# A change to a kernel

A Trainium2 kernel in raw Bass for eight cores. Each change is traced through the code before it is run; then its result is given, and at the end why.

## The inputs

From the reference program:

~~~python
kernel_name = 'mk_seq_postln_d1_jaxref_2048_823dc1'
def setup_inputs(seed: int = 0):
    np.random.seed(seed)
    _w = jnp.asarray
    def _L0_attn_setup():
        import jax, jax.numpy as jnp
        import numpy as np
        import math
        B, T, DIM, NH = (2, 2048, 2048, 16)
        HD = DIM // NH
        def rotate_half(x):
            h = x.shape[-1] // 2
            return jnp.concatenate([-x[..., h:], x[..., :h]], axis=-1)
        def rope_tables(t_len, rot_dim, base=10000.0, dtype=jnp.float32):
            inv_freq = 1.0 / base ** (jnp.arange(0, rot_dim, 2, dtype=dtype) / rot_dim)
            t = jnp.arange(t_len, dtype=dtype)
            ang = jnp.einsum('i,j->ij', t, inv_freq)
            return (jnp.sin(ang), jnp.cos(ang))
        def apply_rope(q, k, sin, cos):
            h = q.shape[-1] // 2
            q1, q2 = (q[..., :h], q[..., h:])
            k1, k2 = (k[..., :h], k[..., h:])
            sin = sin[None, None]
            cos = cos[None, None]
            q1r = q1 * cos + rotate_half(q1) * sin
            k1r = k1 * cos + rotate_half(k1) * sin
            return (jnp.concatenate([q1r, q2], axis=-1), jnp.concatenate([k1r, k2], axis=-1))
        key = jax.random.key(seed)
        ks = jax.random.split(key, 5)
        s = 1.0 / math.sqrt(DIM)
        return {'x': jax.random.normal(ks[0], (B, T, DIM), jnp.float32), 'wq': jax.random.normal(ks[1], (DIM, DIM), jnp.float32) * s, 'wk': jax.random.normal(ks[2], (DIM, DIM), jnp.float32) * s, 'wv': jax.random.normal(ks[3], (DIM, DIM), jnp.float32) * s, 'wo': jax.random.normal(ks[4], (DIM, DIM), jnp.float32) * s}
    _L0_attn_in = _L0_attn_setup()
    def _L0_ffn_setup():
        import jax, jax.numpy as jnp
        import numpy as np
        DIM = 2048
        HID = 5632
        ZERO_POINT = 128.0
        def _qlinear(x, wq, scale):
            W = (wq.astype(jnp.float32) - ZERO_POINT) * scale[:, None]
            return jnp.einsum('bsd,hd->bsh', x, W)
        key = jax.random.key(seed)
        ks = jax.random.split(key, 7)
        B, S = (4, 2048)
        sg = jax.random.uniform(ks[1], (HID,)) * (0.02 / np.sqrt(DIM)) + 0.0001
        su = jax.random.uniform(ks[3], (HID,)) * (0.02 / np.sqrt(DIM)) + 0.0001
        sd = jax.random.uniform(ks[5], (DIM,)) * (0.02 / np.sqrt(HID)) + 0.0001
        return {'x': jax.random.normal(ks[0], (B, S, DIM), dtype=jnp.float32), 'wq_gate': jax.random.randint(ks[2], (HID, DIM), 0, 256, dtype=jnp.int32), 's_gate': sg, 'wq_up': jax.random.randint(ks[4], (HID, DIM), 0, 256, dtype=jnp.int32), 's_up': su, 'wq_down': jax.random.randint(ks[6], (DIM, HID), 0, 256, dtype=jnp.int32), 's_down': sd}
    _L0_ffn_in = _L0_ffn_setup()
    _d = {
        "L0_attn_x": _L0_attn_in["x"],
        "L0_attn_wq": _L0_attn_in["wq"],
        "L0_attn_wk": _L0_attn_in["wk"],
        "L0_attn_wv": _L0_attn_in["wv"],
        "L0_attn_wo": _L0_attn_in["wo"],
        "L0_ffn_wq_gate": _L0_ffn_in["wq_gate"],
        "L0_ffn_s_gate": _L0_ffn_in["s_gate"],
        "L0_ffn_wq_up": _L0_ffn_in["wq_up"],
        "L0_ffn_s_up": _L0_ffn_in["s_up"],
        "L0_ffn_wq_down": _L0_ffn_in["wq_down"],
        "L0_ffn_s_down": _L0_ffn_in["s_down"],
    }
    _x0 = _d["L0_attn_x"]
    _d["L0_attn_x"] = jax.random.normal(jax.random.fold_in(jax.random.key(seed), 1), (8, 2048, 2048), dtype=_x0.dtype)
    del _x0
    return _d
~~~

## The kernel

This version passes the check below. Parts that the changes do not touch are left out, as marked.

~~~python
import math
import numpy as np
import ml_dtypes
import concourse.bass as bass
import concourse.mybir as mybir
from concourse.bass_utils import run_bass_kernel_spmd
F32 = mybir.dt.float32
BF16 = mybir.dt.bfloat16
I32 = mybir.dt.int32
AF = mybir.ActivationFunctionType
AL = mybir.AluOpType
bfdt = ml_dtypes.bfloat16
T = 2048
D = 2048
# ... lines 15 to 17 left out
NT = 16
NDI = 16
NHT = 44
# ... lines 21 to 26 stand in the diff
ARENA_F32_COLS = 53120
KB = 1024
OFF_XT = 0
OFF_WO = 64 * KB
OFF_QT = 96 * KB
# ... lines 32 to 41 left out
OFF_ACCB = 184 * KB
OFF_LROW = 186 * KB
OFF_RB = 190 * KB
OFF_YST = 194 * KB
NW = 5
# ... lines 47 to 64 stand in the diff
OFF_SU = OFF_C + 432
OFF_LQ = OFF_C + 624
# ... lines 67 to 77 left out
def build_program():
    nc = bass.Bass("TRN2", target_bir_lowering=False)
    x_h = nc.dram_tensor("x", [T, D], F32, kind="ExternalInput").ap()
    xT_h = nc.dram_tensor("xT", [D, T], F32, kind="ExternalInput").ap()
    wq_h = nc.dram_tensor("wq_c", [NH, 128, D], F32, kind="ExternalInput").ap()
# ... lines 83 to 90 stand in the diff
    sd_h = nc.dram_tensor("sd_b", [128, 2048], F32, kind="ExternalInput").ap()
    out_h = nc.dram_tensor("out", [T, D], F32, kind="ExternalOutput").ap()
    y_sp = nc.dram_tensor("y_sp", [NH, 128, T], BF16, kind="Internal").ap()
    rl_sp = nc.dram_tensor("rl_sp", [NM, 512], F32, kind="Internal").ap()
    x1f = nc.dram_tensor("x1f", [T, D], F32, kind="Internal").ap()
    x1b = nc.dram_tensor("x1b", [T, D], BF16, kind="Internal").ap()
    r_sp = nc.dram_tensor("r_sp", [T // 2, D], F32, kind="Internal").ap()
# ... lines 98 to 105 left out
    AB = nc.alloc_sbuf_tensor("AB", [128, ARENA_F32_COLS], F32)
    PS = nc.alloc_psum_tensor("PS", [128, 4096], F32)
    ps_ap = PS.ap()
    def f32(off_b, p, cols):
        return AB.ap()[0:p, off_b // 4: off_b // 4 + cols]
    def bf16(off_b, p, cols):
        return AB.ap()[0:p, off_b // 4: off_b // 4 + cols // 2].bitcast(BF16)
    def bank(b, n=1):
        return ps_ap[:, b * 512:(b + n) * 512]
    XT = bf16(OFF_XT, 128, NDI * 2048)
    QT = [bf16(OFF_QT + i * 4096, 128, 2048) for i in range(2)]
    KT = [bf16(OFF_KT + i * 4096, 128, 2048) for i in range(2)]
    V = [bf16(OFF_V + i * 4096, 128, 2048) for i in range(2)]
    VTS = bf16(OFF_VTS, 128, 2048)
    W = [bf16(OFF_W + i * 4096, 128, 2048) for i in range(NW)]
# ... lines 121 to 130 left out
    RB = [f32(OFF_RB + i * 2048, 128, 512) for i in range(2)]
    YST = [bf16(OFF_YST + i * 1024, 128, 512) for i in range(3)]
# ... lines 133 to 157 stand in the diff
    MV2 = [f32(OFF_MV2 + i * 64, 128, 16) for i in range(2)]
# ... lines 159 to 164 stand in the diff
    xt_ld = [sem(f"xt_ld{i}") for i in range(NDI)]
    w_ld = [sem(f"w_ld{i}") for i in range(NW)]
    wo_ld = [sem(f"wo_ld{i}") for i in range(NH)]
    pe_pro = sem("pe_pro"); pe_job = sem("pe_job"); pe_s = sem("pe_s"); pe_pv = sem("pe_pv"); pe_l = sem("pe_l")
    act_pro = sem("act_pro"); act_job = sem("act_job"); act_exp = sem("act_exp"); act_l = sem("act_l")
    dve_k0 = sem("dve_k0"); dve_rp = sem("dve_rp"); dve_rope = sem("dve_rope")
    dve_acc = sem("dve_acc"); dve_r = sem("dve_r"); dve_y = sem("dve_y")
    vt_ld = [sem(f"vt_ld{i}") for i in range(4)]
    lq_ld = [sem(f"lq_ld{i}") for i in range(2)]
    rl_st = [sem(f"rl_st{i}") for i in range(2)]
    rb_ld = [sem(f"rb_ld{i}") for i in range(2)]
# ... lines 176 to 183 stand in the diff
    act_sq = sem("act_sq"); act_no = sem("act_no")
# ... lines 185 to 197 stand in the diff
    def jobs_done_in(s):
        h, r = divmod(s, 32)
        if h >= NH - 1:
            return []
        return [j for j in range(12) if 6 * r <= 16 * j + 15 < 6 * r + 6]
# ... lines 203 to 208 stand in the diff
        @blk.sync
        def _(s_):
# ... lines 211 to 222 left out
            for s in range(NU + 9):
# ... lines 224 to 265 left out
                if s == 508:
# ... lines 267 to 272 stand in the diff
                    s_.dma_start(out=XRS[tt % 2], in_=x_h[(tt + 2) * 128:(tt + 3) * 128, :]).then_inc(x_ld[tt % 2], 16)
                if tt in (4, 8):
                    cq = 2 if tt == 4 else 3
                    s_.wait_ge(pe_o, tt)
                    for i in range(3):
                        s_.wait_ge(y_st[i], y_stored(60 + cq, i))
                    s_.dma_start(out=YTB[cq % 2].rearrange("p (h t) -> p h t", h=NH),
# ... lines 280 to 315 stand in the diff
            for t8 in range(8):
                if t8 >= 2:
                    s_.wait_ge(out_st[t8 % 2], 16 * (t8 // 2))
                s_.dma_start(out=T2[t8 % 2], in_=r_sp[t8 * 128:(t8 + 1) * 128, :]).then_inc(t2_ld[t8 % 2], 16)
                if t8 >= 1:
                    s_.wait_ge(dve_n2, t8)
# ... lines 322 to 330 stand in the diff
                s_.wait_ge(act_n2, tt + 1)
                s_.dma_start(out=out_h[(8 + tt) * 128:(9 + tt) * 128, 1024:2048], in_=R[tt][:, 1024:2048]).then_inc(out_st[3], 16)
            s_.wait_ge(out_st[0], 16 * 4)
            s_.wait_ge(out_st[1], 16 * 4)
# ... lines 335 to 337 left out
        def _(g):
# ... lines 339 to 344 left out
            for hh in range(1, NH):
                for t3 in range(3):
# ... lines 347 to 354 left out
                    src = (wq_h, wk_h, wv_h)[t3]
                    g.dma_start(out=W[wi % NW], in_=src[hh]).then_inc(w_ld[wi % NW], 16)
                if 2 <= hh < 10:
                    g.dma_start(out=WO[hh - 2], in_=wo_h[(hh - 2) * 128:(hh - 1) * 128, :]).then_inc(wo_ld[hh - 2], 16)
# ... lines 359 to 392 stand in the diff
            t.wait_ge(w_ld[1], 16)
            for di in range(NDI):
                t.wait_ge(xt_ld[di], 16)
                for wi in range(2):
                    for c in range(4):
                        mm = t.matmul(bank(4 * wi + c)[:, 0:512], W[wi][:, di * 128:(di + 1) * 128],
# ... lines 399 to 438 left out
            for s in range(NU):
# ... lines 440 to 445 left out
                if h < NH - 1:
                    for f in range(6 * r, 6 * r + 6):
                        j, di = divmod(f, 16)
                        G = 4 + 12 * h + j
# ... lines 450 to 472 left out
            for tt in range(NT):
# ... lines 474 to 483 left out
                for y in range(NH):
                    if tt == 0:
                        t.wait_ge(wo_ld[y], 16)
                    for c in range(4):
                        mm = t.matmul(bank((tt % 2) * 4 + c)[:, 0:512],
                                      YTB[cq % 2][:, y * 512 + (tt % 4) * 128:y * 512 + (tt % 4 + 1) * 128],
                                      WO[y][:, c * 512:(c + 1) * 512],
# ... lines 491 to 524 stand in the diff
                    g_tail = 7 if p == 7 else 10
# ... lines 526 to 532 stand in the diff
                            mm = down(p, h2, tt)
# ... lines 534 to 539 stand in the diff
                        mm.then_inc(pe_wd, 1)
                    t.wait_ge(dve_wq, p * NG + NG)
                    for tt in range(8):
                        for h2 in range(4 * g_tail, NHT):
                            mm = down(p, h2, tt)
                        mm.then_inc(pe_dn, 1)
        @blk.scalar
        def _(sc):
# ... lines 548 to 566 left out
            for s in range(NU):
# ... lines 568 to 570 left out
                for j in jobs_done_in(s):
                    G = 4 + 12 * h + j
# ... lines 573 to 584 left out
            sums_row(NM - 1)
            for tt in range(NT):
                q = tt % 2
# ... lines 588 to 609 stand in the diff
                sc.wait_ge(dve_ag2, 8 + tt + 1)
                sc.activation(SD2[1][:, tt:tt + 1], MV2[1][:, 2 * tt + 1:2 * tt + 2], AF.Sqrt,
                              bias=EPS, scale=1.0).then_inc(act_sq2, 1)
                sc.wait_ge(dve_m2, 1 + tt + 1)
                sc.activation(R[tt][:, 1024:2048], R[tt][:, 1024:2048], AF.Identity,
                              bias=NM2[1][:, tt:tt + 1], scale=RS2[1][:, tt:tt + 1]).then_inc(act_n2, 1)
        @blk.vector
        def _(v):
# ... lines 618 to 657 left out
            for s in range(NU):
# ... lines 659 to 684 left out
                if k == 7 and s >= 15:
# ... lines 686 to 741 stand in the diff
                    n = 8 * p + tt
                    v.wait_ge(pe_dn, n + 1)
                    if 1 <= p < 4:
                        v.wait_ge(r_st[tt], 16 * p)
                    v.tensor_tensor(residual(p, tt), bank(tt)[:, 0:512],
# ... lines 747 to 755 stand in the diff
                def aggregate(p, tt):
# ... lines 757 to 767 stand in the diff
                        if p * NG + gq + 3 < (th + 1) * 4 * NG:
                            wd_dequant(p * NG + gq + 3)
                        if dc >= 1 and gq < 2:
# ... lines 771 to 778 stand in the diff
            def finish_tile(tt):
                v.wait_ge(act_sq2, 1 + tt + 1)
# ... lines 781 to 793 left out
def _host_prep(inputs):
# ... lines 795 to 799 left out
    wg = np.asarray(inputs["L0_ffn_wq_gate"], dtype=np.int32)
    wu = np.asarray(inputs["L0_ffn_wq_up"], dtype=np.int32)
    wd = np.asarray(inputs["L0_ffn_wq_down"], dtype=np.int32)
    sg = np.asarray(inputs["L0_ffn_s_gate"], dtype=np.float32)
    su = np.asarray(inputs["L0_ffn_s_up"], dtype=np.float32)
    sd = np.asarray(inputs["L0_ffn_s_down"], dtype=np.float32)
# ... lines 806 to 815 stand in the diff
        "su_c": np.ascontiguousarray(su.reshape(NHT, 128).T),
        "sd_b": np.ascontiguousarray(np.tile(sd.reshape(1, 2048), (128, 1))),
# ... lines 818 to 830 left out
~~~

## The check

Each version is built for the chip and then run in the instruction-level simulator with its race detector on. The run must end, and the outputs must be finite and agree with the reference within bounds. A version can fail by a data race, a semaphore race, a deadlock, NaN or inf, wrong values, a read of memory that it has not written, or a refusal by the build. The simulator fills memory that was never written with NaN and refuses most reads of bytes that still belong to an earlier tile.

## Change 1, to the kernel above

~~~diff
--- before.py
+++ after.py
@@ -21,6 +21,10 @@
 NG = 11
 NM = 4 * NH
 NU = 8 * NM
+NQ = NHT // 2
+NB = 2 * NQ
+RAW_OF = ((0, 1, 2), (0, 2, 1))
+WD_OF = ((2, 1), (1, 2))
 C_SHIFT = 24.0
 ASCL = 1.0 / math.sqrt(HD)
 EPS = 1e-5
@@ -47,18 +51,24 @@
 NP = 8
 OFF_YTB = 0
 OFF_WOB = 32 * KB
-OFF_X1T = 96 * KB
-OFF_GU = 128 * KB
-OFF_X1O = (192 * KB, 152 * KB)
+OFF_XR = 96 * KB
+OFF_RAW = 128 * KB
+OFF_ROU = (152 * KB, 176 * KB, 184 * KB)
 OFF_XRS = 160 * KB
-OFF_ROU = 176 * KB
-OFF_HT = 0
-OFF_GS = 88 * KB
-OFF_R = 88 * KB
-OFF_WD = 152 * KB
+OFF_E1 = 0
+OFF_E7 = 8 * KB
+OFF_E6 = 16 * KB
+OFF_HT = 24 * KB
+OFF_HT2 = 152 * KB
+OFF_T2 = 152 * KB
+OFF_YZ = (168 * KB, 184 * KB)
+OFF_G = (182 * KB, 174 * KB)
+OFF_S = 176 * KB
+OFF_SUM = (198 * KB, 192 * KB)
 OFF_SD = 168 * KB
 OFF_RR = 176 * KB
 OFF_XC = 192 * KB
+OFF_R = (0, 8 * KB, 16 * KB, 96 * KB, 104 * KB, 112 * KB, 120 * KB, 128 * KB)
 OFF_C = 204 * KB
 OFF_ONB = OFF_C
 OFF_SG = OFF_C + 256
@@ -83,8 +93,8 @@
     wk_h = nc.dram_tensor("wk_c", [NH, 128, D], F32, kind="ExternalInput").ap()
     wv_h = nc.dram_tensor("wv_c", [NH, 128, D], F32, kind="ExternalInput").ap()
     wo_h = nc.dram_tensor("wo_T", [D, D], F32, kind="ExternalInput").ap()
-    wg_h = nc.dram_tensor("wg_c", [NHT, 128, 2048], I32, kind="ExternalInput").ap()
-    wu_h = nc.dram_tensor("wu_c", [NHT, 128, 2048], I32, kind="ExternalInput").ap()
+    wg_h = nc.dram_tensor("wg_c", [NQ, 128, 4096], I32, kind="ExternalInput").ap()
+    wu_h = nc.dram_tensor("wu_c", [NQ, 128, 4096], I32, kind="ExternalInput").ap()
     wd_h = nc.dram_tensor("wd_c", [4 * NG, 128, 2048], I32, kind="ExternalInput").ap()
     sg_h = nc.dram_tensor("sg_c", [128, NHT], F32, kind="ExternalInput").ap()
     su_h = nc.dram_tensor("su_c", [128, NHT], F32, kind="ExternalInput").ap()
@@ -133,25 +143,32 @@
     ONB = bf16(OFF_ONB, 128, 128)
     YTB = [bf16(OFF_YTB + i * 16 * KB, 128, NH * 512) for i in range(2)]
     WO = [bf16(OFF_WO + y * 4096 if y < 8 else OFF_WOB + (y - 8) * 4096, 128, 2048) for y in range(NH)]
-    X1T = bf16(OFF_X1T, 128, NDI * 1024)
+    XR = bf16(OFF_XR, 128, NDI * 1024)
     XRS = [f32(OFF_XRS + i * 8192, 128, 2048) for i in range(2)]
-    ROU = [f32(OFF_ROU + i * 8192, 128, 2048) for i in range(2)]
-    X1O = [f32(OFF_X1O[i], 128, 2048) for i in range(2)]
+    ROU = [f32(OFF_ROU[i], 128, 2048) for i in range(3)]
     BST = [f32(OFF_BST + i * 96, 128, 24) for i in range(2)]
     MV = [f32(OFF_MV + i * 8, 128, 2) for i in range(2)]
     SDV = [f32(OFF_SDV + i * 4, 128, 1) for i in range(2)]
     RS = [f32(OFF_RS + i * 4, 128, 1) for i in range(2)]
     NMR = [f32(OFF_NM + i * 4, 128, 1) for i in range(2)]
-    HT = bf16(OFF_HT, 128, NHT * 1024)
-    GW = [bf16(OFF_GU + i * 8192, 128, 2048) for i in range(3)]
-    UW = [bf16(OFF_GU + i * 8192 + 4096, 128, 2048) for i in range(3)]
-    GS = [f32(OFF_GS + i * 4096, 128, 1024) for i in range(2)]
-    WD = [bf16(OFF_WD + i * 4096, 128, 2048) for i in range(4)]
+    E1 = bf16(OFF_E1, 128, 4096)
+    E6 = bf16(OFF_E6, 128, 4096)
+    E7 = bf16(OFF_E7, 128, 4096)
+    HT = [bf16(OFF_HT + h * 2048 if h < 36 else OFF_HT2 + (h - 36) * 2048, 128, 1024) for h in range(NHT)]
+    RAW = [bf16(OFF_RAW + i * 8192, 128, 4096) for i in range(3)]
+    SUM = [[bf16(OFF_SUM[i] + k * 2048, 128, 1024) for k in range(3)] for i in range(2)]
+    SUMX = [HT[h] for h in (33, 34, 35)]
+    YZ = [f32(OFF_YZ[i], 128, 1536) for i in range(2)]
+    G12 = f32(OFF_G[0], 128, 512)
+    G21 = f32(OFF_G[1], 128, 512)
+    S2 = f32(OFF_S, 128, 512)
+    S5 = f32(OFF_S + 2048, 128, 512)
+    S1 = f32(OFF_S + 4096, 128, 512)
     SDB = f32(OFF_SD, 128, 2048)
     RR = [f32(OFF_RR + i * 2048, 128, 512) for i in range(8)]
-    T2 = [f32(OFF_RR + i * 8192, 128, 2048) for i in range(2)]
-    XC = [f32(OFF_XC + i * 2048, 128, 512) for i in range(4)]
-    R = [f32(OFF_R + i * 8192, 128, 2048) for i in range(8)]
+    T2 = [f32(OFF_T2 + i * 8192, 128, 2048) for i in range(2)]
+    XC = [f32(OFF_XC + i * 2048, 128, 512) for i in range(3)]
+    R = [f32(OFF_R[i], 128, 2048) for i in range(8)]
     SGC = f32(OFF_SG, 128, NHT)
     SUC = f32(OFF_SU, 128, NHT)
     BS2 = [f32(OFF_BS2 + i * 768, 128, 192) for i in range(2)]
@@ -159,6 +176,23 @@
     SD2 = [f32(OFF_SD2 + i * 32, 128, 8) for i in range(2)]
     RS2 = [f32(OFF_RS2 + i * 32, 128, 8) for i in range(2)]
     NM2 = [f32(OFF_NM2 + i * 32, 128, 8) for i in range(2)]
+    def xq(k, j, c0, n):
+        return XR.rearrange("p (d j t) -> p d j t", j=2, t=512)[:, 8 * k + c0:8 * k + c0 + n, j, :]
+    def eq(e, c0, n):
+        return e.rearrange("p (d t) -> p d t", t=512)[:, c0:c0 + n, :]
+    def sums(th, b):
+        return SUMX if (th, b) == (1, 1) else SUM[b % 2]
+    def raw(th, b):
+        return RAW[RAW_OF[th][b % 3]]
+    def wd(gi):
+        th = gi // (4 * NG)
+        return RAW[WD_OF[th][gi % 4 // 2]][:, gi % 2 * 2048:(gi % 2 + 1) * 2048]
+    def raw_count(th, b):
+        i = RAW_OF[th][b % 3]
+        n = b // 3 + 1
+        if th == 1:
+            n += len([c for c in range(NB) if RAW_OF[0][c % 3] == i])
+        return n
     def sem(name):
         return nc.alloc_semaphore(name)
     c_tab = sem("c_tab")
@@ -176,8 +210,8 @@
     y_st = [sem(f"y_st{i}") for i in range(3)]
     yt_ld = [sem(f"yt_ld{i}") for i in range(2)]
     x_ld = [sem(f"x_ld{i}") for i in range(2)]
-    x1f_st = [sem(f"x1f_st{i}") for i in range(2)]
-    x1b_st = [sem(f"x1b_st{i}") for i in range(2)]
+    x1f_st = [sem(f"x1f_st{i}") for i in range(3)]
+    x1b_st = [sem(f"x1b_st{i}") for i in range(3)]
     x1t_ld = [sem(f"x1t_ld{i}") for i in range(NDI)]
     pe_o = sem("pe_o")
     dve_ra = sem("dve_ra"); dve_st = sem("dve_st"); dve_ag = sem("dve_ag"); dve_rs = sem("dve_rs"); dve_nm = sem("dve_nm")
@@ -185,13 +219,14 @@
     gu_ld = [sem(f"gu_ld{i}") for i in range(3)]
     wd_ld = [sem(f"wd_ld{i}") for i in range(4)]
     sd_ld = sem("sd_ld")
-    xc_ld = [sem(f"xc_ld{i}") for i in range(4)]
+    xc_ld = [sem(f"xc_ld{i}") for i in range(3)]
     r_st = [sem(f"r_st{i}") for i in range(8)]
     t2_ld = [sem(f"t2_ld{i}") for i in range(2)]
     out_st = [sem(f"out_st{i}") for i in range(4)]
+    pool_t = sem("pool_t"); pool_v = sem("pool_v")
     pe_gu = sem("pe_gu"); pe_wd = sem("pe_wd"); pe_dn = sem("pe_dn")
-    act_sil = sem("act_sil"); act_sq2 = sem("act_sq2"); act_n2 = sem("act_n2")
-    dve_dq = sem("dve_dq"); dve_ht = sem("dve_ht"); dve_wq = sem("dve_wq"); dve_de = sem("dve_de"); dve_ad = sem("dve_ad")
+    act_s = sem("act_s"); act_sil = sem("act_sil"); act_sq2 = sem("act_sq2"); act_n2 = sem("act_n2")
+    dve_e = sem("dve_e"); dve_dq = sem("dve_dq"); dve_yz = sem("dve_yz"); dve_cc = sem("dve_cc"); dve_ht = sem("dve_ht"); dve_wq = sem("dve_wq"); dve_de = sem("dve_de"); dve_ad = sem("dve_ad")
     dve_s2 = sem("dve_s2"); dve_ag2 = sem("dve_ag2"); dve_r2 = sem("dve_r2"); dve_m2 = sem("dve_m2"); dve_n2 = sem("dve_n2")
     def job_at(s):
         return 4 + 12 * (s // 32) + (6 * (s % 32)) // 16
@@ -203,6 +238,8 @@
     def l_bank(m):
         s = 8 * m + 9
         return 7 - job_at(s) % 2 if s < 32 * (NH - 1) else 6 + m % 2
+    def x1_stored(tiles, i):
+        return 16 * len([t for t in range(tiles) if t % 3 == i])
     def y_stored(m, i):
         return 16 * len([q for q in range(m + 1) if q % 3 == i])
     with nc.Block() as blk:
@@ -267,6 +304,7 @@
                     s_.wait_ge(dve_rope, 5 + 2 * (NH - 1))
                     for tt in range(2):
                         s_.dma_start(out=XRS[tt], in_=x_h[tt * 128:(tt + 1) * 128, :]).then_inc(x_ld[tt], 16)
+            tr_order = [k * 8 + d for d in range(8) for k in range(2)]
             for tt in range(NT):
                 if tt + 2 < NT:
                     s_.wait_ge(dve_ra, tt + 1)
@@ -280,36 +318,37 @@
                                  in_=y_sp[:, :, cq * 512:(cq + 1) * 512].rearrange("h p t -> p h t")
                                  ).then_inc(yt_ld[cq % 2], 16)
                 s_.wait_ge(act_no, tt + 1)
-                s_.dma_start(out=x1f[tt * 128:(tt + 1) * 128, :], in_=X1O[tt % 2]).then_inc(x1f_st[tt % 2], 16)
+                s_.dma_start(out=x1f[tt * 128:(tt + 1) * 128, :], in_=ROU[tt % 3]).then_inc(x1f_st[tt % 3], 16)
                 if tt == 9:
-                    s_.wait_ge(x1b_st[0], 16 * 4)
-                    s_.wait_ge(x1b_st[1], 16 * 4)
+                    for i in range(3):
+                        s_.wait_ge(x1b_st[i], x1_stored(8, i))
                 if 9 <= tt <= 14:
-                    for di in range(3 * (tt - 9), min(3 * (tt - 9) + 3, NDI)):
-                        s_.dma_start_transpose(X1T[:, di * 1024:(di + 1) * 1024],
+                    for di in tr_order[3 * (tt - 9):3 * (tt - 9) + 3]:
+                        s_.dma_start_transpose(XR[:, di * 1024:(di + 1) * 1024],
                                                x1b[0:1024, di * 128:(di + 1) * 128]).then_inc(x1t_ld[di], 16)
-            s_.dma_start(out=SDB, in_=sd_h).then_inc(sd_ld, 16)
-            s_.wait_ge(x1f_st[0], 16 * 8)
-            s_.wait_ge(x1f_st[1], 16 * 8)
-            s_.wait_ge(x1b_st[0], 16 * 8)
-            s_.wait_ge(x1b_st[1], 16 * 8)
-            for n in range(4):
-                s_.dma_start(out=XC[n], in_=x1f[n * 128:(n + 1) * 128, 0:512]).then_inc(xc_ld[n], 16)
+            for i in range(3):
+                s_.wait_ge(x1f_st[i], x1_stored(NT, i))
+                s_.wait_ge(x1b_st[i], x1_stored(NT, i))
             def xc_load(n):
                 th, q = divmod(n, 32)
                 dc, tt = divmod(q, 8)
                 tg = th * 8 + tt
-                s_.dma_start(out=XC[n % 4], in_=x1f[tg * 128:(tg + 1) * 128, dc * 512:(dc + 1) * 512]
-                             ).then_inc(xc_ld[n % 4], 16)
-            s_.wait_ge(pe_gu, 2 * NHT)
-            for di in range(NDI):
-                s_.dma_start_transpose(X1T[:, di * 1024:(di + 1) * 1024],
+                s_.dma_start(out=XC[n % 3], in_=x1f[tg * 128:(tg + 1) * 128, dc * 512:(dc + 1) * 512]
+                             ).then_inc(xc_ld[n % 3], 16)
+            s_.wait_ge(pe_gu, 7 * NB)
+            for di in tr_order:
+                s_.dma_start_transpose(XR[:, di * 1024:(di + 1) * 1024],
                                        x1b[1024:2048, di * 128:(di + 1) * 128]).then_inc(x1t_ld[di], 16)
+            s_.wait_ge(dve_ht, 4 * NQ)
+            s_.dma_start(out=SDB, in_=sd_h).then_inc(sd_ld, 16)
+            for n in range(3):
+                xc_load(n)
             for n in range(32):
                 dc, tt = divmod(n, 8)
                 s_.wait_ge(dve_ad, n + 1)
                 s_.dma_start(out=r_sp[tt * 128:(tt + 1) * 128, dc * 512:(dc + 1) * 512], in_=RR[tt]).then_inc(r_st[tt], 16)
-                xc_load(n + 4)
+                if n + 3 < 32:
+                    xc_load(n + 3)
             for tt in range(8):
                 s_.wait_ge(r_st[tt], 16 * 4)
             s_.wait_ge(dve_s2, 32)
@@ -322,9 +361,14 @@
                     s_.dma_start(out=out_h[(t8 - 1) * 128:t8 * 128, :], in_=T2[(t8 - 1) % 2]).then_inc(out_st[(t8 - 1) % 2], 16)
             s_.wait_ge(dve_n2, 8)
             s_.dma_start(out=out_h[7 * 128:8 * 128, :], in_=T2[1]).then_inc(out_st[1], 16)
-            for n in range(32, 60):
+            s_.wait_ge(pe_gu, 14 * NB)
+            s_.wait_ge(dve_ht, 8 * NQ)
+            s_.dma_start(out=SDB, in_=sd_h).then_inc(sd_ld, 16)
+            for n in range(32, 35):
+                xc_load(n)
+            for n in range(32, 61):
                 s_.wait_ge(dve_ad, n + 1)
-                xc_load(n + 4)
+                xc_load(n + 3)
             for tt in range(8):
                 s_.wait_ge(dve_n2, 8 + tt + 1)
                 s_.dma_start(out=out_h[(8 + tt) * 128:(9 + tt) * 128, 0:1024], in_=R[tt][:, 0:1024]).then_inc(out_st[2], 16)
@@ -359,34 +403,51 @@
             g.wait_ge(pe_job, 184)
             for y in range(8, NH):
                 g.dma_start(out=WO[y], in_=wo_h[y * 128:(y + 1) * 128, :]).then_inc(wo_ld[y], 16)
-            def gu_load(i):
-                g.dma_start(out=GW[i % 3], in_=wg_h[i % NHT]).then_inc(gu_ld[i % 3], 16)
-                g.dma_start(out=UW[i % 3], in_=wu_h[i % NHT]).then_inc(gu_ld[i % 3], 16)
+            def raw_load(th, b):
+                src = (wg_h, wu_h)[b % 2]
+                g.dma_start(out=raw(th, b), in_=src[b // 2]).then_inc(gu_ld[RAW_OF[th][b % 3]], 16)
+            def wd_load(gi):
+                g.dma_start(out=wd(gi), in_=wd_h[gi % (4 * NG)]).then_inc(wd_ld[gi % 4], 16)
             for tt in range(NT):
                 g.wait_ge(act_no, tt + 1)
-                g.dma_start(out=x1b[tt * 128:(tt + 1) * 128, :], in_=X1O[tt % 2]).then_inc(x1b_st[tt % 2], 16)
+                g.dma_start(out=x1b[tt * 128:(tt + 1) * 128, :], in_=ROU[tt % 3]).then_inc(x1b_st[tt % 3], 16)
                 if tt == 2:
-                    for i in range(3):
-                        gu_load(i)
+                    for b in range(3):
+                        raw_load(0, b)
             for th in range(2):
-                for i in (range(3, NHT + 3) if th == 0 else range(NHT + 3, 2 * NHT)):
-                    g.wait_ge(pe_gu, 2 * (i - 3) + 2)
-                    gu_load(i)
-                    if i == th * NHT + 30:
-                        if th == 0:
-                            g.wait_ge(x1f_st[1], 16 * 8)
-                            g.wait_ge(x1b_st[1], 16 * 8)
-                        else:
-                            g.wait_ge(pe_dn, 32)
-                        for gi in range(th * 4 * NG, th * 4 * NG + 4):
-                            g.dma_start(out=WD[gi % 4], in_=wd_h[gi % (4 * NG)]).then_inc(wd_ld[gi % 4], 16)
+                for b in range(NB):
+                    n = th * NB + b
+                    if 3 <= b + 2 < NB:
+                        g.wait_ge(pe_gu, 7 * n)
+                        raw_load(th, b + 2)
+                    elif th == 1 and b == 0:
+                        g.wait_ge(pe_dn, 32)
+                        raw_load(1, 2)
+                    elif b == NB - 2:
+                        g.wait_ge(pe_gu, 7 * n)
+                        wd_load(4 * NG * th)
+                        wd_load(4 * NG * th + 1)
+                    g.wait_ge(act_s, 3 * n + 2)
+                    g.tensor_tensor(S2, S2, S5, AL.add).then_inc(pool_t, 1)
+                    g.wait_ge(dve_yz, n + 1)
+                    g.wait_ge(act_s, 3 * n + 3)
+                    g.tensor_tensor(YZ[b % 2][:, 1024:1536], YZ[b % 2][:, 0:512], S1, AL.add).then_inc(pool_v, 1)
+                g.wait_ge(pe_gu, 7 * NB * (th + 1))
+                wd_load(4 * NG * th + 2)
+                wd_load(4 * NG * th + 3)
                 for gi in range(th * 4 * NG + 4, (th + 1) * 4 * NG):
                     po, go = divmod(gi - 4, NG)
                     if go == NG - 1:
                         g.wait_ge(pe_dn, 8 * (po + 1))
                     else:
                         g.wait_ge(pe_wd, (NG - 1) * po + go + 1)
-                    g.dma_start(out=WD[gi % 4], in_=wd_h[gi % (4 * NG)]).then_inc(wd_ld[gi % 4], 16)
+                    wd_load(gi)
+                    if gi == 36:
+                        g.wait_ge(pe_gu, 7 * (NB - 1))
+                        raw_load(1, 0)
+                if th == 0:
+                    g.wait_ge(pe_wd, 3 * (NG - 1) + 9)
+                    raw_load(1, 1)
         @blk.tensor
         def _(t):
             t.wait_ge(w_ld[0], 16)
@@ -491,34 +552,67 @@
                                       start=(y == 0), stop=(y == NH - 1))
                 mm.then_inc(pe_o, 1)
             for th in range(2):
-                for ht in range(NHT):
-                    i = th * NHT + ht
-                    par = i % 2
-                    t.wait_ge(dve_dq, i + 1)
-                    if i < 2:
-                        t.wait_ge(dve_ra, 15 + i)
-                    elif ht < 2:
-                        t.wait_ge(dve_de, 28 + 4 * ht)
+                for b in range(NB):
+                    n = th * NB + b
+                    first = th == 0 and b < 2
+                    base = 4 * (b % 2)
+                    rw, sm = raw(th, b), sums(th, b)
+                    t.wait_ge(dve_dq, 5 * n + 5)
+                    if first:
+                        t.wait_ge(dve_ra, 15 + b)
+                    elif b < 2:
+                        t.wait_ge(dve_de, 28 + 4 * b)
                     else:
-                        t.wait_ge(dve_ht, i - 1)
-                    for di in range(NDI):
-                        if ht == 0:
+                        t.wait_ge(dve_cc, n - 1)
+                        if b % 2 == 0:
+                            t.wait_ge(act_sil, 4 * (n // 2))
+                        else:
+                            t.wait_ge(dve_ht, 4 * (n // 2))
+                    for di in range(8):
+                        if b == 0:
                             t.wait_ge(x1t_ld[di], 16 * (th + 1))
-                        for c in range(2):
-                            mm = t.matmul(bank(par * 4 + c)[:, 0:512], GW[i % 3][:, di * 128:(di + 1) * 128],
-                                          X1T[:, di * 1024 + c * 512:di * 1024 + (c + 1) * 512],
-                                          start=(di == 0), stop=(di == NDI - 1))
+                        mm = t.matmul(bank(base)[:, 0:512], sm[0][:, di * 128:(di + 1) * 128],
+                                      XR[:, di * 1024:di * 1024 + 512], start=(di == 0), stop=(di == 7))
                     mm.then_inc(pe_gu, 1)
-                    for di in range(NDI):
-                        for c in range(2):
-                            mm = t.matmul(bank(par * 4 + 2 + c)[:, 0:512], UW[i % 3][:, di * 128:(di + 1) * 128],
-                                          X1T[:, di * 1024 + c * 512:di * 1024 + (c + 1) * 512],
-                                          start=(di == 0), stop=(di == NDI - 1))
+                    for di in range(8):
+                        if b == 0:
+                            t.wait_ge(x1t_ld[8 + di], 16 * (th + 1))
+                        mm = t.matmul(bank(base + 1)[:, 0:512], sm[1][:, di * 128:(di + 1) * 128],
+                                      XR[:, (8 + di) * 1024 + 512:(9 + di) * 1024], start=(di == 0), stop=(di == 7))
+                    mm.then_inc(pe_gu, 1)
+                    if b == 0:
+                        t.wait_ge(dve_e, 10 * th + 4)
+                    for di in range(8):
+                        mm = t.matmul(bank(base + 2)[:, 0:512], sm[2][:, di * 128:(di + 1) * 128],
+                                      E1[:, di * 512:(di + 1) * 512], start=(di == 0), stop=(di == 7))
+                    mm.then_inc(pe_gu, 1)
+                    if b == 0:
+                        t.wait_ge(dve_e, 10 * th + 6)
+                    t.wait_ge(act_s, 3 * n + 1)
+                    for di in range(8):
+                        mm = t.matmul(bank(base)[:, 0:512], rw[:, 2048 + di * 128:2048 + (di + 1) * 128],
+                                      XR[:, (8 + di) * 1024:(8 + di) * 1024 + 512], start=False, stop=(di == 7), skip_group_check=True)
+                    mm.then_inc(pe_gu, 1)
+                    if b == 0:
+                        t.wait_ge(dve_e, 10 * th + 10)
+                    t.wait_ge(act_s, 3 * n + 2)
+                    for di in range(8):
+                        mm = t.matmul(bank(base + 1)[:, 0:512], rw[:, 3072 + di * 128:3072 + (di + 1) * 128],
+                                      XR[:, di * 1024 + 512:(di + 1) * 1024], start=False, stop=(di == 7), skip_group_check=True)
+                    mm.then_inc(pe_gu, 1)
+                    t.wait_ge(act_s, 3 * n + 3)
+                    for di in range(8):
+                        mm = t.matmul(bank(base + 2)[:, 0:512], rw[:, 1024 + di * 128:1024 + (di + 1) * 128],
+                                      E6[:, di * 512:(di + 1) * 512], start=False, stop=(di == 7), skip_group_check=True)
+                    mm.then_inc(pe_gu, 1)
+                    for di in range(8):
+                        mm = t.matmul(bank(base + 3)[:, 0:512], rw[:, di * 128:(di + 1) * 128],
+                                      E7[:, di * 512:(di + 1) * 512], start=(di == 0), stop=(di == 7))
                     mm.then_inc(pe_gu, 1)
                 def down(p, h2, tt):
                     gi = p * NG + h2 // 4
-                    return t.matmul(bank(tt)[:, 0:512], HT[:, h2 * 1024 + tt * 128:h2 * 1024 + (tt + 1) * 128],
-                                    WD[gi % 4][:, (h2 % 4) * 512:(h2 % 4 + 1) * 512],
+                    return t.matmul(bank(tt)[:, 0:512], HT[h2][:, tt * 128:(tt + 1) * 128],
+                                    wd(gi)[:, (h2 % 4) * 512:(h2 % 4 + 1) * 512],
                                     start=(h2 == 0), stop=(h2 == NHT - 1))
                 for dc in range(4):
                     p = th * 4 + dc
@@ -526,7 +620,9 @@
                     t.wait_ge(dve_wq, p * NG + 1)
                     for tt in range(8):
                         if dc == 0:
-                            t.wait_ge(dve_ht, NHT * (th + 1) - (1 if tt < 4 else 0))
+                            t.wait_ge(act_sil, 4 * NQ * (th + 1))
+                            t.wait_ge(dve_cc, NB * (th + 1) - (1 if tt < 4 else 0))
+                            t.wait_ge(dve_ht, 4 * NQ * (th + 1) - (4 if tt < 4 else 2))
                         else:
                             t.wait_ge(dve_de, 8 * (p - 1) + tt + 1)
                         for h2 in range(4):
@@ -534,6 +630,8 @@
                     mm.then_inc(pe_wd, 1)
                     for gq in range(1, g_tail):
                         t.wait_ge(dve_wq, p * NG + gq + 1)
+                        if dc == 0 and gq == 5:
+                            t.wait_ge(dve_ht, 4 * NQ * (th + 1))
                         for h2 in range(4 * gq, 4 * gq + 4):
                             for tt in range(8):
                                 mm = down(p, h2, tt)
@@ -588,22 +686,42 @@
                 sc.wait_ge(dve_ag, tt + 1)
                 sc.activation(SDV[q], MV[q][:, 1:2], AF.Sqrt, bias=EPS, scale=1.0).then_inc(act_sq, 1)
                 sc.wait_ge(dve_nm, tt + 1)
-                if tt == 0:
-                    for i in range(3):
-                        sc.wait_ge(y_st[i], y_stored(NM - 1, i))
-                if tt >= 2:
-                    sc.wait_ge(x1f_st[q], 16 * (tt // 2))
-                    sc.wait_ge(x1b_st[q], 16 * (tt // 2))
-                sc.activation(X1O[q], ROU[q], AF.Identity, bias=NMR[q], scale=RS[q]).then_inc(act_no, 1)
+                sc.activation(ROU[tt % 3], ROU[tt % 3], AF.Identity, bias=NMR[q], scale=RS[q]).then_inc(act_no, 1)
+            def product_copy(n, k, dst, col):
+                sc.wait_ge(pe_gu, 7 * n + k)
+                if n >= 1:
+                    if k == 1:
+                        sc.wait_ge(dve_yz, n)
+                    elif k == 2:
+                        sc.wait_ge(pool_t, n)
+                    else:
+                        sc.wait_ge(pool_v, n)
+                sc.copy(dst, bank(4 * (n % 2) + col)[:, 0:512]).then_inc(act_s, 1)
+            sc.wait_ge(x1f_st[1], x1_stored(14, 1))
+            sc.wait_ge(x1b_st[1], x1_stored(14, 1))
             for th in range(2):
-                for ht in range(NHT):
-                    i = th * NHT + ht
-                    sc.wait_ge(pe_gu, 2 * i + 1)
-                    if i >= 2:
-                        sc.wait_ge(dve_ht, i - 1)
-                    sc.activation(GS[i % 2], bank((i % 2) * 4, 2)[:, 0:1024], AF.Silu,
-                                  bias=0.0, scale=SGC[:, ht:ht + 1]).then_inc(act_sil, 1)
-                    if th == 1 and ht == 2:
+                for q in range(NQ):
+                    n = th * NB + 2 * q
+                    ht0, ht1 = q, q + NQ
+                    product_copy(n, 1, S2, 0)
+                    product_copy(n, 2, S5, 1)
+                    product_copy(n, 3, S1, 2)
+                    sc.wait_ge(dve_yz, n + 1)
+                    if n >= 2:
+                        sc.wait_ge(dve_ht, 2 * n - 2)
+                    sc.activation(G21, bank(0)[:, 0:512], AF.Silu, bias=0.0,
+                                  scale=SGC[:, ht1:ht1 + 1]).then_inc(act_sil, 1)
+                    sc.activation(G12, bank(1)[:, 0:512], AF.Silu, bias=0.0,
+                                  scale=SGC[:, ht0:ht0 + 1]).then_inc(act_sil, 1)
+                    product_copy(n + 1, 1, S2, 0)
+                    sc.wait_ge(dve_cc, n + 1)
+                    sc.activation(YZ[0][:, 512:1024], YZ[0][:, 512:1024], AF.Silu, bias=0.0,
+                                  scale=SGC[:, ht1:ht1 + 1]).then_inc(act_sil, 1)
+                    sc.activation(YZ[0][:, 1024:1536], YZ[0][:, 1024:1536], AF.Silu, bias=0.0,
+                                  scale=SGC[:, ht0:ht0 + 1]).then_inc(act_sil, 1)
+                    product_copy(n + 1, 2, S5, 1)
+                    product_copy(n + 1, 3, S1, 2)
+                    if th == 1 and q == 1:
                         sc.wait_ge(dve_ag2, 8)
                         sc.activation(SD2[0], MV2[0][:, 1:16:2], AF.Sqrt, bias=EPS, scale=1.0).then_inc(act_sq2, 1)
             for tt in range(8):
@@ -686,56 +804,121 @@
                     y_scale((s - 15) // 8)
             recip(NM - 1)
             y_scale(NM - 1)
-            def gu_dequant(i):
-                v.wait_ge(gu_ld[i % 3], 32 * (i // 3 + 1))
-                v.tensor_scalar(GW[i % 3], GW[i % 3], -128.0, None, AL.add)
-                v.tensor_scalar(UW[i % 3], UW[i % 3], -128.0, None, AL.add).then_inc(dve_dq, 1)
+            def w_sums(th, b):
+                n = th * NB + b
+                rw, sm = raw(th, b), sums(th, b)
+                v.wait_ge(gu_ld[RAW_OF[th][b % 3]], 16 * raw_count(th, b))
+                v.tensor_scalar(rw, rw, -128.0, None, AL.add).then_inc(dve_dq, 1)
+                if (th, b) == (1, 1):
+                    v.wait_ge(pe_wd, 3 * (NG - 1) + 9)
+                elif n >= 2:
+                    v.wait_ge(pe_gu, 7 * (n - 1))
+                v.wait_ge(dve_dq, 5 * n + 1)
+                v.tensor_tensor(sm[0], rw[:, 1024:2048], rw[:, 2048:3072], AL.add).then_inc(dve_dq, 1)
+                v.tensor_tensor(sm[1], rw[:, 0:1024], rw[:, 3072:4096], AL.add).then_inc(dve_dq, 1)
+                v.tensor_tensor(sm[2], rw[:, 3072:4096], rw[:, 2048:3072], AL.add).then_inc(dve_dq, 1)
+                v.wait_ge(dve_dq, 5 * n + 4)
+                v.tensor_tensor(rw[:, 0:2048], rw[:, 0:2048], rw[:, 2048:4096], AL.subtract).then_inc(dve_dq, 1)
             def wd_dequant(gi):
                 v.wait_ge(wd_ld[gi % 4], 16 * (gi // 4 + 1))
-                v.tensor_scalar(WD[gi % 4], WD[gi % 4], -128.0, None, AL.add).then_inc(dve_wq, 1)
+                v.tensor_scalar(wd(gi), wd(gi), -128.0, None, AL.add).then_inc(dve_wq, 1)
+            def e_sums_a(th, c0):
+                for di in range(c0, c0 + 4):
+                    v.wait_ge(x1t_ld[di], 16 * (th + 1))
+                    v.wait_ge(x1t_ld[8 + di], 16 * (th + 1))
+                v.tensor_tensor(eq(E1, c0, 4), xq(0, 0, c0, 4), xq(1, 1, c0, 4), AL.add).then_inc(dve_e, 1)
+                v.tensor_tensor(eq(E7, c0, 4), xq(1, 0, c0, 4), xq(1, 1, c0, 4), AL.add).then_inc(dve_e, 1)
+                v.wait_ge(dve_e, 10 * th + 2 + 3 * c0 // 4)
+                v.tensor_tensor(xq(1, 0, c0, 4), xq(1, 0, c0, 4), xq(0, 0, c0, 4), AL.subtract).then_inc(dve_e, 1)
+            def e_sums_b(th):
+                for c0 in (0, 4):
+                    v.tensor_tensor(eq(E6, c0, 4), xq(0, 0, c0, 4), xq(0, 1, c0, 4), AL.add).then_inc(dve_e, 1)
+                v.wait_ge(dve_e, 10 * th + 8)
+                for c0 in (0, 4):
+                    v.tensor_tensor(xq(0, 1, c0, 4), xq(0, 1, c0, 4), xq(1, 1, c0, 4), AL.subtract).then_inc(dve_e, 1)
             for tt in range(NT):
                 q = tt % 2
                 v.wait_ge(pe_o, tt + 1)
                 v.wait_ge(x_ld[q], 16 * (tt // 2 + 1))
-                if tt >= 2:
-                    v.wait_ge(act_no, tt - 1)
-                v.tensor_tensor(ROU[q], bank(q * 4, 4)[:, 0:2048], XRS[q], AL.add).then_inc(dve_ra, 1)
+                if tt >= 3:
+                    v.wait_ge(x1f_st[tt % 3], x1_stored(tt, tt % 3))
+                    v.wait_ge(x1b_st[tt % 3], x1_stored(tt, tt % 3))
+                v.tensor_tensor(ROU[tt % 3], bank(q * 4, 4)[:, 0:2048], XRS[q], AL.add).then_inc(dve_ra, 1)
+                if tt == 15:
+                    e_sums_b(0)
                 v.wait_ge(dve_ra, tt + 1)
                 for c in range(4):
-                    v.bn_stats(BST[q][:, 6 * c:6 * c + 6], ROU[q][:, c * 512:(c + 1) * 512]).then_inc(dve_st, 1)
+                    v.bn_stats(BST[q][:, 6 * c:6 * c + 6], ROU[tt % 3][:, c * 512:(c + 1) * 512]).then_inc(dve_st, 1)
                 v.wait_ge(dve_st, 4 * (tt + 1))
                 v.bn_aggr(MV[q], BST[q]).then_inc(dve_ag, 1)
                 v.wait_ge(act_sq, tt + 1)
                 v.reciprocal(RS[q], SDV[q]).then_inc(dve_rs, 1)
                 v.wait_ge(dve_rs, tt + 1)
                 v.scalar_tensor_tensor(NMR[q], MV[q][:, 0:1], -1.0, RS[q], AL.mult, AL.mult).then_inc(dve_nm, 1)
+                if tt == 12:
+                    for i in range(3):
+                        v.wait_ge(y_st[i], y_stored(NM - 1, i))
+                    w_sums(0, 0)
                 if tt == 13:
-                    gu_dequant(0)
-                    gu_dequant(1)
+                    w_sums(0, 1)
+                    e_sums_a(0, 0)
+                if tt == 14:
+                    e_sums_a(0, 4)
             for th in range(2):
-                for ht in range(NHT):
-                    i = th * NHT + ht
-                    v.wait_ge(act_sil, i + 1)
-                    v.wait_ge(pe_gu, 2 * i + 2)
-                    v.scalar_tensor_tensor(HT[:, ht * 1024:(ht + 1) * 1024], bank((i % 2) * 4 + 2, 2)[:, 0:1024],
-                                           SUC[:, ht:ht + 1], GS[i % 2], AL.mult, AL.mult).then_inc(dve_ht, 1)
-                    if ht + 2 < NHT:
-                        gu_dequant(i + 2)
-                    if th == 1 and ht == 3:
+                for b in range(NB):
+                    n = th * NB + b
+                    q = b // 2
+                    ht0, ht1 = q, q + NQ
+                    base = 4 * (b % 2)
+                    yz = YZ[b % 2]
+                    if 1 <= b < NB - 1:
+                        w_sums(th, b + 1)
+                    if th == 0 and b == 1:
+                        v.wait_ge(x1f_st[2], x1_stored(15, 2))
+                        v.wait_ge(x1b_st[2], x1_stored(15, 2))
+                    if th == 0 and b == 28:
+                        v.wait_ge(x1f_st[0], x1_stored(NT, 0))
+                        v.wait_ge(x1b_st[0], x1_stored(NT, 0))
+                    if th == 1 and b == 28:
+                        v.wait_ge(out_st[0], 16 * 4)
+                        v.wait_ge(out_st[1], 16 * 4)
+                    v.wait_ge(pe_gu, 7 * n + 5)
+                    v.wait_ge(pool_t, n + 1)
+                    v.tensor_tensor(yz[:, 0:1024].rearrange("p (k t) -> p k t", k=2),
+                                    bank(base, 2).rearrange("p (k t) -> p k t", k=2),
+                                    S2.unsqueeze(1).to_broadcast([128, 2, 512]), AL.subtract).then_inc(dve_yz, 1)
+                    if b % 2 == 1:
+                        v.wait_ge(act_sil, 2 * n)
+                        v.scalar_tensor_tensor(HT[ht0][:, 512:1024], bank(5)[:, 0:512], SUC[:, ht0:ht0 + 1], G12,
+                                               AL.mult, AL.mult).then_inc(dve_ht, 1)
+                        v.scalar_tensor_tensor(HT[ht1][:, 0:512], bank(4)[:, 0:512], SUC[:, ht1:ht1 + 1], G21,
+                                               AL.mult, AL.mult).then_inc(dve_ht, 1)
+                    v.wait_ge(pe_gu, 7 * n + 7)
+                    v.wait_ge(pool_v, n + 1)
+                    v.wait_ge(dve_yz, n + 1)
+                    v.tensor_tensor(yz[:, 512:1536], bank(base + 2, 2)[:, 0:1024], yz[:, 512:1536],
+                                    AL.add).then_inc(dve_cc, 1)
+                    if b % 2 == 1:
+                        v.wait_ge(act_sil, 2 * n + 2)
+                        v.wait_ge(dve_cc, n + 1)
+                        v.scalar_tensor_tensor(HT[ht1][:, 512:1024], yz[:, 512:1024], SUC[:, ht1:ht1 + 1],
+                                               YZ[0][:, 512:1024], AL.mult, AL.mult).then_inc(dve_ht, 1)
+                        v.scalar_tensor_tensor(HT[ht0][:, 0:512], yz[:, 1024:1536], SUC[:, ht0:ht0 + 1],
+                                               YZ[0][:, 1024:1536], AL.mult, AL.mult).then_inc(dve_ht, 1)
+                    if th == 1 and b == 3:
                         v.wait_ge(act_sq2, 1)
                         v.reciprocal(RS2[0], SD2[0]).then_inc(dve_r2, 1)
                         v.wait_ge(dve_r2, 1)
                         v.scalar_tensor_tensor(NM2[0], MV2[0][:, 0:16:2], -1.0, RS2[0], AL.mult, AL.mult
                                                ).then_inc(dve_m2, 1)
                         v.wait_ge(dve_m2, 1)
-                    if th == 1 and 5 <= ht < 21 and ht % 2 == 1:
-                        t8 = (ht - 5) // 2
+                    if th == 1 and 4 <= b < 20 and b % 2 == 0:
+                        t8 = (b - 4) // 2
                         v.wait_ge(t2_ld[t8 % 2], 16 * (t8 // 2 + 1))
                         v.tensor_scalar(T2[t8 % 2], T2[t8 % 2], RS2[0][:, t8:t8 + 1], NM2[0][:, t8:t8 + 1],
                                         AL.mult, AL.add).then_inc(dve_n2, 1)
-                    if ht == 40:
-                        for gi in range(th * 4 * NG, th * 4 * NG + 3):
-                            wd_dequant(gi)
+                for gi in range(th * 4 * NG, th * 4 * NG + 3):
+                    wd_dequant(gi)
                 def residual(p, tt):
                     return RR[tt] if p < 4 else R[tt][:, (p % 4) * 512:(p % 4 + 1) * 512]
                 def evict(p, tt):
@@ -747,9 +930,9 @@
                                     SDB[:, (p % 4) * 512:(p % 4 + 1) * 512], AL.mult).then_inc(dve_de, 1)
                 def add_stats(p, tt):
                     n = 8 * p + tt
-                    v.wait_ge(xc_ld[n % 4], 16 * (n // 4 + 1))
+                    v.wait_ge(xc_ld[n % 3], 16 * (n // 3 + 1))
                     v.wait_ge(dve_de, n + 1)
-                    v.tensor_tensor(residual(p, tt), residual(p, tt), XC[n % 4], AL.add).then_inc(dve_ad, 1)
+                    v.tensor_tensor(residual(p, tt), residual(p, tt), XC[n % 3], AL.add).then_inc(dve_ad, 1)
                     v.wait_ge(dve_ad, n + 1)
                     o = tt * 24 + (p % 4) * 6
                     v.bn_stats(BS2[p // 4][:, o:o + 6], residual(p, tt)).then_inc(dve_s2, 1)
@@ -757,11 +940,16 @@
                     v.wait_ge(dve_s2, 8 * p + tt + 1)
                     v.bn_aggr(MV2[p // 4][:, 2 * tt:2 * tt + 2], BS2[p // 4][:, tt * 24:tt * 24 + 24]
                               ).then_inc(dve_ag2, 1)
-                if th == 0:
-                    v.wait_ge(sd_ld, 16)
+                v.wait_ge(sd_ld, 16 * (th + 1))
                 for dc in range(4):
                     p = th * 4 + dc
                     for gq in range(NG):
+                        if p == 2 and gq in (4, 6):
+                            e_sums_a(1, 2 * gq - 8)
+                        if p == 2 and gq == 8:
+                            e_sums_b(1)
+                        if p == 3 and gq == 8:
+                            w_sums(1, 0)
                         if gq == 10 and p < 7:
                             for tt in range(8):
                                 evict(p, tt)
@@ -771,8 +959,7 @@
                             for tt in range(4 * gq, 4 * gq + 4):
                                 add_stats(p - 1, tt)
                     if p == 3:
-                        gu_dequant(NHT)
-                        gu_dequant(NHT + 1)
+                        w_sums(1, 1)
                         for tt in range(8):
                             add_stats(3, tt)
                             aggregate(3, tt)
@@ -806,10 +993,15 @@
     def wblk(w, n):
         return np.ascontiguousarray(
             w.T.reshape(NDI, 128, n, 128).transpose(2, 1, 0, 3).reshape(n, 128, D))
+    def wpair(w):
+        b = wblk(w, NHT)
+        lo, hi = b[:NQ], b[NQ:]
+        return np.ascontiguousarray(np.concatenate(
+            [lo[:, :, 1024:], hi[:, :, :1024], hi[:, :, 1024:], lo[:, :, :1024]], axis=2))
     shared = {
         "wq_c": wblk(wq, NH), "wk_c": wblk(wk, NH), "wv_c": wblk(wv, NH),
         "wo_T": np.ascontiguousarray(wo.T),
-        "wg_c": wblk(wg, NHT), "wu_c": wblk(wu, NHT),
+        "wg_c": wpair(wg), "wu_c": wpair(wu),
         "wd_c": np.ascontiguousarray(
             wd.T.reshape(NG, 4, 128, 4, 512).transpose(3, 0, 2, 1, 4).reshape(4 * NG, 128, 2048)),
         "sg_c": np.ascontiguousarray(sg.reshape(NHT, 128).T),
~~~

### Trace

1. The diff, in order.
- Constants: `NQ=22`, `NB=44`, slot maps `RAW_OF` and `WD_OF`, and new byte offsets.
- Host layout: `wg_h`, `wu_h` become [22,128,4096], packed by `wpair`.
- Views: `XR`, three `ROU`, `E1/E6/E7`, a split `HT`, `RAW`, `SUM`, `YZ`, `G12/G21`, `S2/S5/S1`, three `XC`, moved `T2` and `R`.
- Semaphores: `x1f_st`/`x1b_st` become three, `xc_ld` three, with new `pool_t`, `pool_v`, `act_s`, `dve_e`, `dve_yz`, `dve_cc`.
- SP: transpose order, x1 stores, later `SDB` and `XC` loads.
- Pool: raw and wd loads, plus two adds per block.
- PE: seven products per block into four banks.
- ACT: normalise in place, three copies and half the Silus per block.
- DVE: weight sums, input sums, combinations, phase change.

2. Is the arithmetic right? `wpair` gives raw = [A12, A21, A22, A11]. `sm` holds A21+A22, A12+A11, A11+A22, and the final subtract leaves A12-A22 and A21-A11. The E sums give B11+B22, B21+B22, B11+B12, with B21-B11 and B12-B22 in place. Bank base holds M2+M4 = C21, base+1 holds M5+M3 = C12, base+2 holds M1+M6, and base+3 holds M7. With S2 = M2+M5, `yz` becomes M4-M5 and M3-M2. Pool adds M1 to the former, and `cc` gives C22 and C11. This is Strassen's scheme and the `HT` halves match.

3. Do the accumulations respect PSUM? The copy of M2 must finish before M4 accumulates on bank base: `t.wait_ge(act_s, 3 * n + 1)` orders it, with +2 and +3 for the other banks. The first matmul of each bank has `start=(di == 0)` and the later group `start=False`. The Trainium skill's PSUM page says such a matmul adds where the written bit is set, as M2 left it. Bank reuse at n=3 waits `dve_cc` 2 and `dve_ht` 4; at n=2 it waits `dve_cc` 1 and `act_sil` 4. The readers of banks 4-5 and 0-1 are covered.

4. Raw slots. `raw_load(th, b + 2)` at b=1 loads block 3 into RAW0 after `pe_gu` 7, so block 0 is finished. The last RAW0 user in the first half is b=42, and `raw_load(1, 0)` waits 7*43=301. RAW2 (b=41) passes to wd after 294, RAW1 (b=43) after 308. `raw(1,1)` is RAW2, last used by gi 41 = p 3, gq 8; `pe_wd` 3*10+9=39 marks exactly that. `raw_count(1,0)` = 1+15 = 16, which agrees with 15 earlier loads.

5. Input sums. `dve_e` counts ten per half: E1 is complete at 4, B21-B11 at 6, everything at 10, as PE waits. At tt=13 DVE needs transposes 0-3 and 8-11, and SP has issued them by tt=11. At tt=14 it needs number 15, issued after `act_no` 15, which depends only on the `dve_nm` already issued. No cycle arises. E1 and E7 overlay YTB[0], last read at tt=11.

6. Is Pool ever in a ring? DVE's `yz` needs `pool_t` n+1, which needs `act_s` 3n+2, which needs product 2. Pool's load before it waits only for block n-1, or at n=44 for `pe_dn` 32, which PE raises before that block. ACT's copy into S2 waits `dve_yz` n, S5 waits `pool_t` n, S1 waits `pool_v` n, so reuse within a half is ordered.

7. First-half overlays. S2/S5/S1/G12 lie at 176-184 KB, where ROU[1] lay; ACT waits `x1_stored(14, 1)` = 80 on both stores. YZ[1] lies over ROU[2], and DVE waits at b=1. HT2 lies over ROU[0], and DVE waits at b=28. Those are closed.

8. Overlays leaving the first half. SDB (168-176 KB) is loaded after `dve_ht` 88, past the last read of YZ[0] and G21. XC at 192-198 KB follows `pe_gu` 308, past SUM[1]. RR at 176-192 KB is written by DVE after its own last combinations, behind `pe_dn`, which PE raises only after its wait for `dve_ht` 88. These hold.

9. Overlays entering the second half. `OFF_RR = 176 * KB` and `OFF_S = 176 * KB`: RR[0] is bytes 176-178 KB, and so is S2. S5 is RR[1], S1 is RR[2], G12 is RR[3], and YZ[1] covers RR[4] to RR[6]. What keeps ACT's copy at n=44 behind the final users of RR[0]?

10. The final users: after the p=3 loop DVE runs `w_sums(1, 1)` and then `add_stats(3, tt)`, which reads and rewrites RR[0], raising `dve_ad` to 25. `bn_stats` reads it again. Then SP does `s_.wait_ge(dve_ad, n + 1)` with n=24 and stores RR[0] to `r_sp`, ending with `r_st[0]` = 64.

11. The writer: `product_copy(44, 1, S2, 0)` waits `pe_gu` 309 and `dve_yz` 44. The latter was met by block 43. No `r_st`, `dve_ad` or `dve_s2` wait stands in the ACT loop before it; the `dve_ag2` wait comes only at the end of q=1, after the copies for blocks 44 to 47.

12. Does `pe_gu` 309 carry the order? PE at th=1, b=0 waits `dve_dq` 225, given by `w_sums(1, 0)` at p=3, gq=8; then `dve_de` 28, given by four evictions at gq=10; then `x1t_ld`, issued after `pe_gu` 308. All precede `add_stats(3, 0)` in DVE order. Product 1 is only eight matmuls, while DVE still has the remaining evictions and the five operations of `w_sums(1, 1)` ahead of it. So ACT's write to S2 is unordered with DVE's read-modify-write of RR[0] and with the store DMA. S5 and S1 stand likewise against RR[1] and RR[2]: product 2 needs no more, and product 3 adds only `dve_e` 14, reached at p=2.

13. Do DVE's own later writes suffer? YZ[1] at b=1 of the second half follows `add_stats` in DVE order, but the stores of RR[4] to RR[6] have no `r_st` wait in the printed DVE lines. That adds a second instance of the same kind, perhaps reached later.

14. Weighing: the counts, the algebra and the rings close. The ACT copies at the start of the second half lack any edge to the last residual adds and stores on the shared bytes, whatever the schedule. A race detector should report this before values are compared; corrupted residual rows would be the consequence otherwise. The forecast is a data race in SBUF at 176 KB.

Verdict before the run: it fails with a data race (chance of passing: 6 in 100).

### Result

The version failed with a data race.

~~~text
RaceCondition: Single-core race (core 0)
READ(AB) without proper synchronization with prior op WRITE(AB) which is Activation instruction #1014, but this READ is only synchronized with Activation instructions through #1013.
Prior Instruction I-21948 : ACT TensorCopy out=[dt.float32@AB_set+45056:[[53120, 128], [1, 512]]] in=[dt.float32@PS_set:[[4096, 128], [1, 512]]]  update:S[act_s]++1
Current Instruction I-26181 : DVE TensorTensor out=[dt.float32@AB_set+45056:[[53120, 128], [1, 512]]] in=[dt.float32@AB_set+45056:[[53120, 128], [1, 512]], dt.float32@AB_set+49152:[[53120, 128], [1, 512]]] op=AluOpType.add  update:S[dve_ad]++1
~~~

## Trying a fix

Steps 9 to 12 found this, step 13 its twin. Column 45056 is byte 176 KB: ACT's `S2` copy raises `act_s`; DVE's `RR[0]` add, whose other input is `XC[0]` (49152), raises `dve_ad`. ACT must follow the last `bn_stats` and stores; DVE's `YZ[1]` write must follow its stores.

~~~diff
--- before.py
+++ after.py
@@ -701,4 +701,8 @@
             sc.wait_ge(x1b_st[1], x1_stored(14, 1))
             for th in range(2):
+                if th == 1:
+                    sc.wait_ge(dve_s2, 32)
+                    for i in range(4):
+                        sc.wait_ge(r_st[i], 16 * 4)
                 for q in range(NQ):
                     n = th * NB + 2 * q
@@ -880,4 +884,7 @@
                         v.wait_ge(x1f_st[0], x1_stored(NT, 0))
                         v.wait_ge(x1b_st[0], x1_stored(NT, 0))
+                    if th == 1 and b == 1:
+                        for i in range(4, 7):
+                            v.wait_ge(r_st[i], 16 * 4)
                     if th == 1 and b == 28:
                         v.wait_ge(out_st[0], 16 * 4)
~~~

`dve_s2` 32 follows every first-half residual add and statistic, and `r_st` 64 marks each tile's fourth store. So `S2`, `S5`, `S1` and `G12` start on free bytes, and `YZ[1]` does too. Neither DVE's path to 32 nor SP's stores need a second-half ACT copy, so no ring forms. The other printed overlays recount as ordered. The remaining risk is a later race or wrong values, since the first run stopped before most of the second half. Chance of passing: 85 in 100.

The patched version passed the check.

The pass confirms that the added waits close the reported pair and leave no deadlock or later race in the simulator; the patched version was not run on a chip. It cures the fault. The `r_st[4]` to `r_st[6]` hunk was not tested alone. Given up is the overlap of block 44's copies with the last residual adds and stores. `S2` itself needs only `dve_s2` 25 and `r_st[0]`, so the waits could stand per buffer.

## Why change 1 failed

The deciding rule, from the code and the message: two engines touching the same bytes, at least one of them writing, need an order carried by semaphores, and `pe_gu` and `dve_yz` gave ACT none behind the last residual work. By the Trainium skill's big-picture page, engines run in parallel and synchronise only through semaphores, so a chip could lose residual rows too (not run). The earlier kernel kept ACT's `GS` at 88 KB, away from `RR`.

The trace in hindsight. The forecast was right. Steps 9 to 12 decided it: the shared 176 KB, the late residual adds and the missing edge into block 44's copy.

Step 13 is false as worded: "have no `r_st` wait in the printed DVE lines". `evict` has `v.wait_ge(r_st[tt], 16 * p)`, 16 to 48 for p 1 to 3; what is missing is the 64 of the last stores. The second fault it names is real, though the message did not report it, and the patched version adds that wait at b=1. Its pass settles in the simulator that the remaining overlays hold.

To carry over. When a change gives scratch buffers of one phase the bytes of another phase's last results, check that the first write of the repeated phase waits for the final reads and stores, not merely for the products that feed it.
